# A change to a kernel

A Trainium2 kernel in raw Bass. Each change is traced through the code before it is run; then its result is given, and at the end why.

## The inputs

From the reference program:

~~~python
kernel_name = 'mk_perceiver_d1_seqx_r4_c2b384'
~~~

The reference program's inputs, by name, type and shape:

~~~text
x: float32 [32, 32, 256]
ctx_1024: float32 [32, 257, 256]
L0_xattn_Wq: float32 [256, 256]
L0_xattn_bq: float32 [256]
L0_xattn_Wk: float32 [256, 256]
L0_xattn_bk: float32 [256]
L0_xattn_Wv: float32 [256, 256]
L0_xattn_bv: float32 [256]
L0_attn_Wq: float32 [256, 1024]
L0_attn_Wk: float32 [256, 1024]
L0_attn_Wv: float32 [256, 1024]
L0_attn_Wo: float32 [1024, 256]
L0_attn_W_feat: float32 [64, 128]
L0_ffn_w1: float32 [1024, 256]
L0_ffn_w2: float32 [256, 1024]
~~~

## The kernel

This version passes the check below. Parts that the changes do not touch are left out, as marked.

~~~python
from contextlib import ExitStack
import concourse.bass as bass
import numpy as np
from concourse import mybir
F32 = mybir.dt.float32
F32R = mybir.dt.float32r
BF16 = mybir.dt.bfloat16
ALU = mybir.AluOpType
ACT = mybir.ActivationFunctionType
AX = mybir.AxisListType
P = 128
B, T, D = 32, 32, 256
L = 257
NG = B * T // P
BG = P // T
DC = D // P
H, HD, NF = 16, 64, 128
E = H * HD
PAIRS = H // 2
HALF = NG // 2
TOK = HALF * P
VW = HD + 1
HID = 4 * D
HC = HID // P
LN_EPS, DEN_EPS, Q_EPS = 1e-5, 1e-6, 1e-5
ROUND = 12582912.0
CB = 3
def build(nc, x, ctx, ctxT, xWq, bq, xWk, bk, xWvT, bv, aWq, aWk, aWv, aWo, Wf, w1T, w2T,
          ident_d, mask_d, seq_d, out):
    with ExitStack() as stack:
        def sem(name):
            return stack.enter_context(nc.semaphore(name))
        def bank(name, shape, dt=F32):
            return stack.enter_context(nc.psum_tensor(name, shape, dt))
# ... lines 35 to 37 left out
            def __init__(self, at):
                self.at = at
            def take(self, name, shape, dt=F32):
                t = nc.alloc_sbuf_tensor_at(name, shape, dt, offset=self.at)
                self.at += (int(np.prod(shape[1:])) * size[dt] + 31) // 32 * 32
                return t
# ... lines 44 to 49 left out
        w2q = keep.take("w2q", [P, HC, D], BF16)
        ident = keep.take("ident", [P, P])
# ... lines 52 to 55 left out
        ones = keep.take("ones", [P, P])
# ... lines 57 to 63 left out
        sm = keep.take("sm", [P, 8, NG])
        wsum = keep.take("wsum", [P, 8])
# ... lines 66 to 72 left out
        wv_hi = keep_v.take("wv_hi", [P, DC, E], F32R)
        wv_lo = keep_v.take("wv_lo", [P, DC, E], F32R)
# ... lines 75 to 79 left out
        z = Region(ctx_at)
        y = z.take("y", [P, NG, E])
        wo = z.take("wo", [P, HC, D])
        work_at = max(end_ctx, z.at)
        z = Region(work_at)
        wv_raw = z.take("wv_raw", [P, DC, E])
        w1_raw = z.take("w1_raw", [P, DC, HID])
        w2_raw = w1_raw
        xwq = z.take("xwq", [P, DC, D])
        xwk = z.take("xwk", [P, DC, D])
        xwv = z.take("xwv", [P, DC, D])
        bvb = z.take("bvb", [P, D])
        m_hi = z.take("m_hi", [P, DC, D], F32R)
        m_lo = z.take("m_lo", [P, DC, D], F32R)
        xwv_hi = z.take("xwv_hi", [P, DC, D], F32R)
        xwv_lo = z.take("xwv_lo", [P, DC, D], F32R)
        v1b = z.take("v1b", [P, D + 2])
        xn = z.take("xn", [P, HALF, D])
        xT_hi = z.take("xT_hi", [P, DC, TOK], F32R)
        xT_lo = z.take("xT_lo", [P, DC, TOK], F32R)
        qkT = [z.take(f"qkT{i}", [P, DC, TOK]) for i in range(2)]
        prob = [z.take(f"prob{i}", [P, L + 3]) for i in range(2)]
        plast = [z.take(f"plast{i}", [P, BG]) for i in range(2)]
        pT = z.take("pT", [P, 2, P])
        pTl = z.take("pTl", [P, P])
        cl = z.take("cl", [P, NG, D])
        av = z.take("av", [P, D])
        avT_hi = z.take("avT_hi", [P, DC, P], F32R)
        avT_lo = z.take("avT_lo", [P, DC, P], F32R)
        xn2 = [z.take(f"xn2_{i}", [P, D]) for i in range(2)]
        z2 = Region(work_at)
        X = [[[z2.take(f"X{h}{t}{hd}", [P, TOK]) for hd in range(2)] for t in range(2)] for h in range(2)]
# ... lines 112 to 124 left out
        top = max(z.at, z2.at, z3.at)
        assert top <= nc.sbuf_usable_end, (top, nc.sbuf_usable_end)
        b0, b1, b2, b3 = (bank(f"b{i}", [P, 512]) for i in range(4))
        b45 = bank("b45", [P, 2, 512])
        b67 = bank("b67", [P, 2, 512])
        b4, b5, b6, b7 = b45[:, 0, :], b45[:, 1, :], b67[:, 0, :], b67[:, 1, :]
        ld_x = [sem(f"ld_x{i}") for i in range(2)]
        ld_c, ld_small, ld_wv, ld_xwv, ld_w1, ld_w2, ld_qk, ld_wo, ld_cl = (
            sem(n) for n in ("ld_consts", "ld_small", "ld_wv", "ld_xwv", "ld_w1", "ld_w2",
                             "ld_qk", "ld_wo", "ld_cl"))
        ld_cT = [sem(f"ld_cT{i}") for i in range(CB)]
        ld_cn = [sem(f"ld_cn{i}") for i in range(CB)]
        stored = [sem(f"stored{i}") for i in range(2)]
        dve_step = sem("dve_step")
        setup_mm, setup_cp, setup_pool, setup_dve = (sem(n) for n in ("setup_mm", "setup_cp", "setup_pool", "setup_dve"))
        split1, w_sum, w_bc, w_scale, w_quant = (
            sem(n) for n in ("split1", "w_sum", "w_bc", "w_scale", "w_quant"))
        ln_var = [sem(f"ln_var{i}") for i in range(3)]
        ln_rstd = [sem(f"ln_rstd{i}") for i in range(3)]
        ln_out = [sem(f"ln_out{i}") for i in range(3)]
        t_sum = sem("t_sum")
        xT_mm, xT_h, xT_l = sem("xT_mm"), sem("xT_h"), sem("xT_l")
        qk_mm, qk_cp = sem("qk_mm"), sem("qk_cp")
        sc_mm, sc_bias, sc_exp, pl_cp = sem("sc_mm"), sem("sc_bias"), sem("sc_exp"), sem("pl_cp")
        pT_mm, pT_cp, pTl_cp = sem("pT_mm"), sem("pT_cp"), sem("pTl_cp")
        av_mm, av_cp, avT_mm, avT_h, avT_l = (sem(n) for n in ("av_mm", "av_cp", "avT_mm", "avT_h", "avT_l"))
# ... lines 151 to 166 left out
        def _(sp):
            def load_ctx(g):
                if g >= CB:
                    sp.wait_ge(sc_mm, g - CB + 1)
                sp.dma_start(cT[g % CB][:], ctxT[:, BG * g:BG * (g + 1), :].rearrange(
                    "(c p) b k -> p c b k", p=P)).then_inc(ld_cT[g % CB], 16)
                if g >= CB:
                    sp.wait_ge(av_mm, g - CB + 1)
                sp.dma_start(cn[g % CB][:], ctx[BG * g:BG * (g + 1), 0:2 * P, :].rearrange(
                    "b (p c) d -> p b c d", c=2)).then_inc(ld_cn[g % CB], 16)
            def load_pair(p):
                for t, w in enumerate((aWq, aWk)):
                    sp.dma_start(wp_raw[:, t], w.rearrange("(c p) n -> p c n", p=P)[:, :, bass.ds(p * P, P)]
                                 ).then_inc(ld_qk, 16)
            for h in range(2):
                sp.dma_start(res[:, HALF * h:HALF * (h + 1), :], x.rearrange("(g p) d -> p g d", p=P)[
                    :, HALF * h:HALF * (h + 1), :]).then_inc(ld_x[h], 16)
            sp.dma_start(xwq[:], xWq.rearrange("(c p) d -> p c d", p=P)).then_inc(ld_small, 16)
            sp.dma_start(xwk[:], xWk.rearrange("(c p) d -> p c d", p=P)).then_inc(ld_small, 16)
            sp.dma_start(bqk[:, 0, :], bq).then_inc(ld_small, 16)
            sp.dma_start(bqk[:, 1, :], bk).then_inc(ld_small, 16)
            sp.dma_start(ident[:], ident_d).then_inc(ld_c, 16)
            sp.dma_start(mask[:], mask_d).then_inc(ld_c, 16)
            sp.dma_start(seq_of[:], seq_d).then_inc(ld_c, 16)
            sp.dma_start(feat[0][0:HD, :], Wf).then_inc(ld_c, 16)
            sp.dma_start(feat[1][HD:P, :], Wf).then_inc(ld_c, 16)
            load_ctx(0)
            sp.dma_start(cl[0:BG, :, :], ctx[:, 2 * P, :].rearrange("(g b) d -> b g d", b=BG)).then_inc(ld_cl, 16)
            sp.dma_start(xwv[:], xWvT.rearrange("(c p) d -> p c d", p=P)).then_inc(ld_xwv, 16)
            sp.dma_start(bvb[:], bv.rearrange("(a d) -> a d", a=1).broadcast_to([P, D])).then_inc(ld_xwv, 16)
            load_ctx(1)
            sp.dma_start(wv_raw[:], aWv.rearrange("(c p) n -> p c n", p=P)).then_inc(ld_wv, 16)
            load_ctx(2)
            sp.dma_start(w1_raw[:], w1T.rearrange("(c p) n -> p c n", p=P)).then_inc(ld_w1, 16)
            load_ctx(3)
            load_ctx(4)
            load_ctx(5)
            load_ctx(6)
            load_ctx(7)
            sp.wait_ge(w_quant, 1)
            sp.dma_start(w2_raw[:].rearrange("p c n -> p (c n)").rearrange("p (c n) -> p c n", c=HC),
                         w2T.rearrange("(c p) n -> p c n", p=P)).then_inc(ld_w2, 16)
            load_pair(0)
            sp.wait_ge(av_mm, NG)
            sp.dma_start(wo[:], aWo.rearrange("(c p) n -> p c n", p=P)).then_inc(ld_wo, 16)
            with sp.Fori(1, PAIRS) as p:
                sp.wait_ge(w_split, p * 4)
                load_pair(p)
            outv = out.rearrange("(g p) d -> g p d", p=P)
            for g in range(NG):
                sp.wait_ge(fin_r, g + 1)
                sp.dma_start(outv[g], fin[g % 2][:]).then_inc(stored[g % 2], 16)
            for s in stored:
                sp.wait_ge(s, 16 * NG // 2)
        @block.gpsimd
        def _(pool):
            nc.gpsimd.memset(ones[:], 1.0).then_inc(setup_pool, 1)
            nc.gpsimd.memset(va[:, :, :, HD:VW], 1.0).then_inc(setup_pool, 1)
            pool.wait_ge(setup_dve, 1)
            for h in range(2):
                pool.wait_ge(ln_var[0], h + 1)
                nc.gpsimd.tensor_tensor(lnr[:, 0, HALF * h:HALF * (h + 1)], lnv[:, 0, HALF * h:HALF * (h + 1)],
                                        mh[:, 0:HALF], ALU.pow).then_inc(ln_rstd[0], 1)
            def add_bias(g):
                pool.wait_ge(ln_out[0], g + 1)
                if g == 0:
                    pool.wait_ge(ld_xwv, 32)
                nc.gpsimd.tensor_tensor(res[:, g, :], res[:, g, :], bvb[:], ALU.add).then_inc(setup_pool, 1)
            def rstd(n, g):
                pool.wait_ge(ln_var[n], g + 1)
                nc.gpsimd.tensor_tensor(lnr[:, n, g:g + 1], lnv[:, n, g:g + 1], mh[:, 0:1],
                                        ALU.pow).then_inc(ln_rstd[n], 1)
            add_bias(0)
            pool.wait_ge(ld_xwv, 32)
            nc.gpsimd.tensor_copy(xwv_hi[:], xwv[:]).then_inc(split1, 1)
            pool.wait_ge(split1, 1)
            nc.gpsimd.tensor_tensor(xwv_lo[:], xwv[:], xwv_hi[:].bitcast(F32), ALU.subtract).then_inc(split1, 1)
            add_bias(1)
            pool.wait_ge(ld_wv, 16)
            nc.gpsimd.tensor_copy(wv_hi[:], wv_raw[:]).then_inc(split1, 1)
            pool.wait_ge(split1, 3)
            nc.gpsimd.tensor_tensor(wv_lo[:], wv_raw[:], wv_hi[:].bitcast(F32), ALU.subtract).then_inc(split1, 1)
            for g in range(NG):
                if g + 2 < NG:
                    add_bias(g + 2)
                rstd(1, g)
            def split_pair(p, waits):
                if waits is not None:
                    pool.wait_ge(a_mm, waits)
                pool.wait_ge(ld_qk, p * 32 + 32)
                ones_c = ones[:].rearrange("p (c n) -> p c n", c=1).broadcast_to([P, DC, P])
                for t in range(2):
                    nc.gpsimd.tensor_tensor(wp_hi[:, t], wp_raw[:, t], ones_c, ALU.mult).then_inc(w_split, 1)
                for t in range(2):
                    pool.wait_ge(w_split, p * 4 + 1 + t)
                    nc.gpsimd.tensor_tensor(wp_lo[:, t], wp_raw[:, t], wp_hi[:, t].bitcast(F32),
                                            ALU.subtract).then_inc(w_split, 1)
            split_pair(0, None)
            with pool.Fori(1, PAIRS) as p:
                split_pair(p, p * 4)
            def round_a(g):
                pool.wait_ge(a_scale, g + 1)
                if g >= 1:
                    pool.wait_ge(aq_r, g)
                nc.gpsimd.tensor_scalar(xr3[:], xn3[:], qsc[:, 2, g:g + 1], ROUND, ALU.mult, ALU.add).then_inc(ar_r, 1)
            def round_h(g):
                pool.wait_ge(h_scale, g + 1)
                if g >= 1:
                    pool.wait_ge(hq_r, g)
                nc.gpsimd.tensor_scalar(hr[:], hid[g % 2][:], qsc[:, 6, g:g + 1], ROUND, ALU.mult,
                                        ALU.add).then_inc(hr_r, 1)
            for i in range(NG + 2):
                if 0 <= i - 2 < NG:
# ... lines 280 to 284 left out
        def _(act):
            def copy(dst, src):
                return nc.scalar.activation(dst, src, ACT.Copy)
            def xT(g):
                act.wait_ge(xT_mm, g + 1)
                if g == HALF:
                    act.wait_ge(qk_mm, 2)
                copy(xT_hi[:, :, (g % HALF) * P:(g % HALF + 1) * P], (b6, b7)[g % 2][:, 0:D].rearrange(
                    "p (c n) -> p c n", c=DC)).then_inc(xT_h, 1)
            def qk(h):
                for c in range(DC):
                    act.wait_ge(qk_mm, 2 * h + c + 1)
                    if h == 0 and c == 0:
                        act.wait_ge(setup_cp, 4)
                    nc.scalar.activation(qkT[h][:, c, :], (b0, b2)[c][:], ACT.Identity,
                                         bias=bqk[:, 2, c:c + 1]).then_inc(qk_cp, 1)
            def exp(g):
                act.wait_ge(sc_bias, g + 1)
                if g >= 2:
                    act.wait_ge(pT_mm, g - 1)
                    act.wait_ge(pl_cp, g - 1)
                nc.scalar.activation(prob[g % 2][:, 0:L], b1[:, 0:L], ACT.Exp, bias=sm[:, 2, g:g + 1],
                                     accum_out=sm[:, 3, g:g + 1]).then_inc(sc_exp, 1)
            def pTc(g):
                act.wait_ge(pT_mm, g + 1)
                if g >= 1:
                    act.wait_ge(av_mm, g)
                copy(pT[:], b3[:, 0:2 * P]).then_inc(pT_cp, 1)
            def avT(g):
                act.wait_ge(avT_mm, g + 1)
                if g >= 1:
                    act.wait_ge(wv_mm, g)
                copy(avT_hi[:], b5[:, 0:D]).then_inc(avT_h, 1)
            def nT(g):
                act.wait_ge(nT_mm, g + 1)
                copy(nT_hi[:, :, g * P:(g + 1) * P], b7[:, 0:D]).then_inc(nT_h, 1)
            def vcopy(g, hh):
                act.wait_ge(v_mm, 2 * g + hh + 1)
                if g == 0:
                    act.wait_ge(setup_pool, 2)
                copy(va[:, g, hh * 8:hh * 8 + 8, 0:HD], (b2[:], b6)[hh].rearrange("p (h d) -> p h d", d=HD)
                     ).then_inc(v_cp, 1)
            def weight_sum(n, raw, junk_out, load):
                act.wait_ge(load, 16)
                nc.scalar.activation(junk_out, raw, ACT.Abs, accum_out=wsum[:, n:n + 1]).then_inc(w_sum, 1)
            for h in range(2):
                for g in range(HALF * h, HALF * (h + 1)):
                    xT(g)
                qk(h)
            for i in range(NG + 4):
                if 0 <= i - 4 < NG:
                    nT(i - 4)
                if 0 <= i - 2 < NG:
                    avT(i - 2)
                if i < NG:
                    exp(i)
                if 0 <= i - 4 < NG:
                    vcopy(i - 4, 0)
                if 0 <= i - 1 < NG:
                    pTc(i - 1)
                if 0 <= i - 4 < NG:
                    vcopy(i - 4, 1)
                if i == 4:
                    weight_sum(0, w1_raw[:], w1q[:], ld_w1)
                if i == 10:
                    weight_sum(1, w2_raw[:], w2q[:].rearrange("p c n -> p (c n)").rearrange(
                        "p (c n) -> p c n", c=DC), ld_w2)
            def squares(s, h, war):
                for t in range(2):
                    act.wait_ge(a_mm, s * 2 + 1 + t)
                    if t == 0 and war is not None:
                        act.wait_ge(f_mm, war)
                    for hd in range(2):
                        o = HD * (1 - hd)
                        nc.scalar.activation(X[h][t][hd][o:o + HD, :], (b0, b1)[t][HD * hd:HD * hd + HD, :],
                                             ACT.Square).then_inc(x_sq, 1)
            def features(s, h, war):
                if war is not None:
                    act.wait_ge(s_mm, war)
                for k in range(4):
                    act.wait_ge(f_mm, s * 4 + 1 + k)
                    nc.scalar.activation(phi[h][k % 2][k // 2][:], (b2, b3)[k % 2][:], ACT.Exp).then_inc(f_exp, 1)
            act.wait_ge(split1, 4)
            squares(0, 0, None)
            squares(1, 1, None)
            features(0, 0, None)
            with act.Fori(1, PAIRS) as p:
                squares(p * 2, 0, p * 8 - 4)
                features(p * 2 - 1, 1, p * 2 - 1)
# ... lines 374 to 376 left out
            def yTc(g):
                act.wait_ge(yT_mm, 2 * g + 1)
                if g >= 2:
                    act.wait_ge(o_mm, g - 1)
                copy(yT[g % 2][:, 0:4, :], b0[:]).then_inc(yT_a, 1)
            def cast_a(g):
                act.wait_ge(ar_r, g + 1)
                if g >= 1:
                    act.wait_ge(aqT_mm, g)
                nc.scalar.activation(aq[:], xr3[:], ACT.Copy, bias=-ROUND).then_inc(aq_r, 1)
            def aqTc(g):
                act.wait_ge(aqT_mm, g + 1)
                if g >= 1:
                    act.wait_ge(h_mm, 2 * g)
                copy(aqT[:], b3[:].bitcast(BF16)[:, 0:D]).then_inc(aqT_cp, 1)
# ... lines 392 to 399 left out
            def cast_h(g):
                act.wait_ge(hr_r, g + 1)
                if g >= 1:
                    act.wait_ge(hqT_mm, g)
                nc.scalar.activation(hq[:], hr[:], ACT.Copy, bias=-ROUND).then_inc(hq_r, 1)
            def hqTc(g):
                act.wait_ge(hqT_mm, g + 1)
                if g >= 1:
                    act.wait_ge(f2_mm, g)
                copy(hqT[:], b6.bitcast(BF16)).then_inc(hqT_cp, 1)
# ... lines 410 to 424 left out
        def _(dve):
            count = [0]
            def link(ins):
                count[0] += 1
                ins.then_inc(dve_step, 1)
                dve.wait_ge(dve_step, count[0])
            def mark(ins):
                count[0] += 1
                ins.then_inc(dve_step, 1)
            def settle():
                dve.wait_ge(dve_step, count[0])
            def stats(n, g0, g1):
                for g in range(g0, g1):
                    mark(nc.vector.bn_stats(lns[:, n, g, :], res[:, g, :]))
                settle()
                for g in range(g0, g1):
                    mark(nc.vector.bn_aggr(lnm[:, n, g, :], lns[:, n, g, :]))
                settle()
                nc.vector.tensor_scalar(lnv[:, n, g0:g1], lnm[:, n, g0:g1, 1], LN_EPS, None,
                                        ALU.add).then_inc(ln_var[n], 1)
            def normalise(dst, n, g):
                dve.wait_ge(ln_rstd[n], g // HALF + 1 if n == 0 else g + 1)
                return nc.vector.tensor_scalar(dst, res[:, g, :], lnm[:, n, g, 0:1], lnr[:, n, g:g + 1],
                                               ALU.subtract, ALU.mult)
            def x_norm(g):
                if g >= HALF:
                    dve.wait_ge(xT_mm, g - HALF + 1)
                    dve.wait_ge(t_sum, g - HALF + 1)
                normalise(xn[:, g % HALF, :], 0, g).then_inc(ln_out[0], 1)
            def xT(g):
                dve.wait_ge(xT_h, g + 1)
                if g == HALF:
                    dve.wait_ge(qk_mm, 2)
                at = slice((g % HALF) * P, (g % HALF + 1) * P)
                nc.vector.tensor_tensor(xT_lo[:, :, at], (b6, b7)[g % 2][:, 0:D].rearrange("p (c n) -> p c n", c=DC),
                                        xT_hi[:, :, at].bitcast(F32), ALU.subtract).then_inc(xT_l, 1)
            def t_dot(g):
                dve.wait_ge(ln_out[0], g + 1)
                if g >= 1:
                    dve.wait_ge(t_sum, g)
                nc.vector.tensor_tensor_reduce(av[:], xn[:, g % HALF, :], v1b[:, 0:D], 1.0, 0.0, ALU.mult,
                                               ALU.add, sm[:, 6, g:g + 1]).then_inc(t_sum, 1)
            nc.vector.memset(mh[:], -0.5).then_inc(setup_dve, 1)
            nc.vector.memset(feat[0][HD:P, :], -0.5).then_inc(setup_dve, 1)
            nc.vector.memset(feat[1][0:HD, :], -0.5).then_inc(setup_dve, 1)
            dve.wait_ge(ld_x[0], 16)
            stats(0, 0, HALF)
# ... lines 472 to 475 left out
            dve.wait_ge(ld_c, 80)
            nc.vector.tensor_copy(identb[:], ident[:]).then_inc(setup_cp, 1)
            dve.wait_ge(setup_mm, 1)
            nc.vector.tensor_copy(m_hi[:], b4.rearrange("p (c d) -> p c d", c=DC)).then_inc(setup_cp, 1)
            dve.wait_ge(setup_cp, 2)
            nc.vector.tensor_tensor(m_lo[:], b4.rearrange("p (c d) -> p c d", c=DC), m_hi[:].bitcast(F32),
                                    ALU.subtract).then_inc(setup_cp, 1)
            dve.wait_ge(setup_mm, 2)
            nc.vector.tensor_copy(bqk[:, 2, :], b5[:, 260:260 + 2 * DC].rearrange("p (c t) -> p c t", c=DC)[:, :, 0]
                                  ).then_inc(setup_cp, 1)
            nc.vector.tensor_copy(v1b[:], b5[:, 0:D + 2]).then_inc(setup_cp, 1)
            for g in range(HALF):
                xT(g)
            dve.wait_ge(setup_cp, 5)
            for g in range(HALF):
                t_dot(g)
            for g in range(HALF, NG):
                x_norm(g)
            for g in range(HALF, NG):
                xT(g)
            for g in range(HALF, NG):
                t_dot(g)
            dve.wait_ge(t_sum, NG)
            link(nc.vector.tensor_scalar(sm[:, 5, :], sm[:, 6, :], v1b[:, D:D + 1], None, ALU.add))
            def pTlc(g):
                dve.wait_ge(pT_cp, g + 1)
                if g >= 1:
                    dve.wait_ge(av_mm, g)
                nc.vector.tensor_copy(pTl[0:BG, :], b3[0:BG, 2 * P:3 * P]).then_inc(pTl_cp, 1)
            def avT(g):
                dve.wait_ge(avT_h, g + 1)
                if g >= 1:
                    dve.wait_ge(wv_mm, g)
                nc.vector.tensor_tensor(avT_lo[:], b5[:, 0:D], avT_hi[:].bitcast(F32),
                                        ALU.subtract).then_inc(avT_l, 1)
            def softmax_bias(g):
                dve.wait_ge(sc_mm, g + 1)
                link(nc.vector.tensor_reduce(sm[:, 0, g:g + 1], b1[:, 0:L], AX.X, ALU.max))
                link(nc.vector.tensor_tensor(sm[:, 1, g:g + 1], sm[:, 0, g:g + 1], sm[:, 5, g:g + 1], ALU.add))
                nc.vector.tensor_tensor(sm[:, 2, g:g + 1], sm[:, 5, g:g + 1], sm[:, 1, g:g + 1],
                                        ALU.subtract).then_inc(sc_bias, 1)
            def avc(g):
                dve.wait_ge(av_mm, g + 1)
                if g >= 1:
                    dve.wait_ge(avT_mm, g)
                nc.vector.tensor_scalar(av[:], b4[:, 0:D], sm[:, 4, g:g + 1], None, ALU.mult).then_inc(av_cp, 1)
            def x1(g):
                dve.wait_ge(wv_mm, g + 1)
                dve.wait_ge(setup_pool, 3 + g)
                nc.vector.tensor_tensor(res[:, g, :], b0[:, 0:D], res[:, g, :], ALU.add).then_inc(x1_cp, 1)
            def x2_norm(g):
                if g >= 2:
                    dve.wait_ge(nT_mm, g - 1)
                normalise(xn2[g % 2][:], 1, g).then_inc(ln_out[1], 1)
            def nT(g):
                dve.wait_ge(nT_h, g + 1)
                nc.vector.tensor_tensor(nT_lo[:, :, g * P:(g + 1) * P], b7[:, 0:D].rearrange("p (c n) -> p c n", c=DC),
                                        nT_hi[:, :, g * P:(g + 1) * P].bitcast(F32), ALU.subtract).then_inc(nT_l, 1)
            def plastc(g):
                dve.wait_ge(sc_exp, g + 1)
                if g >= 2:
                    dve.wait_ge(pT_mm, g - 1)
                nc.vector.tensor_scalar(plast[g % 2][:], seq_of[:], prob[g % 2][:, L - 1:L], None,
                                        ALU.mult).then_inc(pl_cp, 1)
                mark(nc.vector.reciprocal(sm[:, 4, g:g + 1], sm[:, 3, g:g + 1]))
            def weight_scale(n):
                dve.wait_ge(w_bc, n + 1)
                nc.vector.tensor_scalar(wsum[:, 2 + n:3 + n], b5[:, 510:511], 1.0 / (D * HID), Q_EPS,
                                        ALU.mult, ALU.max).then_inc(w_scale, 1)
            def quantise_w(n, raw, dst):
                dve.wait_ge(w_scale, n + 1)
                mark(nc.vector.tensor_scalar(wsum[:, 4:5], wsum[:, 2 + n:3 + n], 0.5, None, ALU.mult))
                link(nc.vector.tensor_scalar(wsum[:, 5:6], wsum[:, 2 + n:3 + n], -0.5, None, ALU.mult))
                link(nc.vector.tensor_scalar(dst, raw, wsum[:, 5:6], None, ALU.is_lt))
                nc.vector.scalar_tensor_tensor(out=dst, in0=raw, scalar=wsum[:, 4:5], in1=dst,
                                               op0=ALU.is_gt, op1=ALU.subtract).then_inc(w_quant, 1)
            for i in range(NG + 5):
                if i == 5 or i == 11:
                    weight_scale(0 if i == 5 else 1)
                if 0 <= i - 2 < NG:
                    settle()
                    avc(i - 2)
                if 0 <= i - 4 < NG:
                    nT(i - 4)
                if i < NG:
                    softmax_bias(i)
                if 0 <= i - 2 < NG:
                    avT(i - 2)
                if i < NG:
                    plastc(i)
                if 0 <= i - 2 < NG:
                    x1(i - 2)
                if 0 <= i - 1 < NG:
                    pTlc(i - 1)
                if 0 <= i - 2 < NG:
                    dve.wait_ge(x1_cp, i - 1)
                    stats(1, i - 2, i - 1)
                    x2_norm(i - 2)
                if i == 5:
                    quantise_w(0, w1_raw[:].rearrange("p c n -> p (c n)"), w1q[:].rearrange("p c n -> p (c n)"))
                if i == 11:
                    quantise_w(1, w2_raw[:].rearrange("p c n -> p (c n)"), w2q[:].rearrange("p c n -> p (c n)"))
            def copies(s, h, war):
                for t in range(2):
                    dve.wait_ge(x_sq, s * 4 + 2 + 2 * t)
                    if t == 0 and war is not None:
                        dve.wait_ge(f_mm, war)
                    for hd in range(2):
                        o = HD * hd
                        nc.vector.tensor_copy(X[h][t][hd][o:o + HD, :], (b0, b1)[t][o:o + HD, :]).then_inc(x_cp, 1)
            def masked(s, h):
                dve.wait_ge(s_mm, s + 1)
                mb = mask[:].rearrange("p (a n) -> p a n", a=1).broadcast_to([P, 2 * HALF, P])
                nc.vector.tensor_tensor(smk[h][:].rearrange("p a (g n) -> p (a g) n", n=P),
                                        b45[:].rearrange("p a (g n) -> p (a g) n", n=P), mb,
                                        ALU.mult).then_inc(s_mask, 1)
            def outputs(s, h, pair):
                dve.wait_ge(n_mm, s + 1)
# ... lines 594 to 617 left out
            def yTc(g):
                dve.wait_ge(yT_mm, 2 * g + 2)
                if g >= 2:
                    dve.wait_ge(o_mm, g - 1)
                nc.vector.tensor_copy(yT[g % 2][:, 4:8, :].rearrange("p c n -> p (c n)"), b1[:]).then_inc(yT_d, 1)
            def x2(g):
                dve.wait_ge(o_mm, g + 1)
                nc.vector.tensor_tensor(res[:, g, :], b2[:, 0:D], res[:, g, :], ALU.add).then_inc(x2_cp, 1)
                dve.wait_ge(x2_cp, g + 1)
                stats(2, g, g + 1)
            def scales(k, n, g, ready):
                link(nc.vector.tensor_scalar(qsc[:, k + 1, g:g + 1], qsc[:, k, g:g + 1], Q_EPS, 1.0 / 127.0,
                                             ALU.max, ALU.mult))
                nc.vector.reciprocal(qsc[:, k + 2, g:g + 1], qsc[:, k + 1, g:g + 1]).then_inc(ready, 1)
                nc.vector.tensor_scalar(qsc[:, k + 3, g:g + 1], qsc[:, k + 1, g:g + 1], wsum[:, 2 + n:3 + n],
                                        None, ALU.mult).then_inc(out_scale[n], 1)
            def quant_a(g):
                if g >= 1:
                    dve.wait_ge(ar_r, g)
                normalise(xn3[:], 2, g).then_inc(ln_out[2], 1)
                dve.wait_ge(ln_out[2], g + 1)
                link(nc.vector.tensor_reduce(qsc[:, 0, g:g + 1], xn3[:], AX.X, ALU.max, apply_absolute_value=True))
                scales(0, 0, g, a_scale)
            def quant_h(g):
                dve.wait_ge(h_act, 2 * g + 2)
                link(nc.vector.tensor_reduce(qsc[:, 4, g:g + 1], hid[g % 2][:], AX.X, ALU.max,
                                             apply_absolute_value=True))
                scales(4, 1, g, h_scale)
            def final(g):
                dve.wait_ge(f2_mm, g + 1)
                dve.wait_ge(out_scale[1], g + 1)
                if g >= 2:
                    dve.wait_ge(stored[g % 2], 16 * (g // 2))
                nc.vector.scalar_tensor_tensor(out=fin[g % 2][:], in0=b7[:, 0:D], scalar=qsc[:, 7, g:g + 1],
                                               in1=res[:, g, :], op0=ALU.mult, op1=ALU.add).then_inc(fin_r, 1)
# ... lines 653 to 665 left out
        def _(pe):
            def three(acc, l_hi, l_lo, r_hi, r_lo, first, last):
                pe.matmul(acc, l_hi, r_lo, start=first, stop=False)
                pe.matmul(acc, l_lo, r_hi, start=False, stop=False)
                return pe.matmul(acc, l_hi, r_hi, start=False, stop=last)
# ... lines 671 to 686 left out
            mm.then_inc(setup_mm, 1)
            def xT(g):
                pe.wait_ge(ln_out[0], g + 1)
                if g == 0:
                    pe.wait_ge(ld_c, 80)
                if g >= 2:
                    pe.wait_ge(xT_l, g - 1)
                for c in range(DC):
                    mm = pe.transpose((b6, b7)[g % 2][:, c * P:(c + 1) * P], xn[:, g % HALF, c * P:(c + 1) * P], ident[:])
                mm.then_inc(xT_mm, 1)
            def qk(h):
                pe.wait_ge(xT_l, HALF * (h + 1))
                if h == 0:
                    pe.wait_ge(setup_cp, 3)
                for m in range(DC):
                    if h == 1:
                        pe.wait_ge(qk_cp, m + 1)
                    for c in range(DC):
                        mm = three((b0, b2)[m][:], m_hi[:, c, m * P:(m + 1) * P], m_lo[:, c, m * P:(m + 1) * P],
                                   xT_hi[:, c, :], xT_lo[:, c, :], c == 0, c == DC - 1)
                    mm.then_inc(qk_mm, 1)
            def scores(g):
                if g == 0:
                    pe.wait_ge(qk_cp, 4)
                pe.wait_ge(ld_cT[g % CB], 16 * (g // CB + 1))
                if g >= 1:
                    pe.wait_ge(sc_exp, g)
                for c in range(DC):
                    for b in range(BG):
                        at = (g % HALF) * P + T * b
                        mm = pe.matmul(b1[T * b:T * (b + 1), 0:L], qkT[g // HALF][:, c, at:at + T],
                                       cT[g % CB][:, c, b, :], start=(c == 0), stop=(c == DC - 1))
                mm.then_inc(sc_mm, 1)
            def pTt(g):
                pe.wait_ge(pl_cp, g + 1)
                if g >= 1:
                    pe.wait_ge(pTl_cp, g)
                for c in range(2):
                    pe.transpose(b3[:, c * P:(c + 1) * P], prob[g % 2][:, c:2 * P:2], ident[:])
                pe.transpose(b3[0:BG, 2 * P:3 * P], plast[g % 2][:], ident[:]).then_inc(pT_mm, 1)
            def avm(g):
                pe.wait_ge(pT_cp, g + 1)
                pe.wait_ge(pTl_cp, g + 1)
                pe.wait_ge(ld_cn[g % CB], 16 * (g // CB + 1))
                if g == 0:
                    pe.wait_ge(ld_cl, 16)
                if g >= 1:
                    pe.wait_ge(av_cp, g)
                pe.matmul(b4[:, 0:D], pTl[0:BG, :], cl[0:BG, g, :], start=True, stop=False, skip_group_check=True)
                for c in range(2):
                    for b in range(BG):
                        mm = pe.matmul(b4[T * b:T * (b + 1), 0:D], pT[:, c, T * b:T * (b + 1)],
                                       cn[g % CB][:, b, c, :], start=False, stop=(c == 1), skip_group_check=True)
                mm.then_inc(av_mm, 1)
            def avTt(g):
                pe.wait_ge(av_cp, g + 1)
                if g == 0:
                    pe.wait_ge(setup_cp, 5)
                if g >= 1:
                    pe.wait_ge(avT_l, g)
                if g == 3:
                    pe.wait_ge(w_scale, 1)
                for c in range(DC):
                    mm = pe.transpose(b5[:, c * P:(c + 1) * P], av[:, c * P:(c + 1) * P], ident[:])
                mm.then_inc(avT_mm, 1)
            def wv(g):
                pe.wait_ge(avT_l, g + 1)
                if g == 0:
                    pe.wait_ge(split1, 2)
                if g >= 1:
                    pe.wait_ge(x1_cp, g)
                for c in range(DC):
                    mm = three(b0[:, 0:D], avT_hi[:, c, :], avT_lo[:, c, :], xwv_hi[:, c, :], xwv_lo[:, c, :],
                               c == 0, c == DC - 1)
                mm.then_inc(wv_mm, 1)
            def nT(g):
                pe.wait_ge(ln_out[1], g + 1)
                if g >= 1:
                    pe.wait_ge(nT_l, g)
                for c in range(DC):
                    mm = pe.transpose(b7[:, c * P:(c + 1) * P], xn2[g % 2][:, c * P:(c + 1) * P], ident[:])
                mm.then_inc(nT_mm, 1)
            def values(g, hh):
                pe.wait_ge(nT_l, g + 1)
                if g == 0:
                    pe.wait_ge(split1, 4)
                if g >= 1:
                    pe.wait_ge(v_cp, 2 * g + hh - 1)
                for c in range(DC):
                    mm = three((b2[:], b6)[hh], nT_hi[:, c, g * P:(g + 1) * P], nT_lo[:, c, g * P:(g + 1) * P],
                               wv_hi[:, c, 512 * hh:512 * (hh + 1)], wv_lo[:, c, 512 * hh:512 * (hh + 1)],
                               c == 0, c == DC - 1)
                mm.then_inc(v_mm, 1)
            def weight_scale(n):
                pe.wait_ge(w_sum, n + 1)
                pe.matmul(b5[:, 510:512], ones[:], wsum[:, n:n + 1].broadcast_to([P, 2]), start=True,
                          stop=True).then_inc(w_bc, 1)
            for h in range(2):
                for g in range(HALF * h, HALF * (h + 1)):
                    xT(g)
                qk(h)
            for i in range(NG + 4):
                if i < NG:
                    scores(i)
                if 0 <= i - 2 < NG:
                    avTt(i - 2)
                if 0 <= i - 4 < NG:
                    values(i - 4, 0)
                if 0 <= i - 2 < NG:
                    wv(i - 2)
                if 0 <= i - 1 < NG:
                    pTt(i - 1)
                if 0 <= i - 4 < NG:
                    values(i - 4, 1)
                if 0 <= i - 1 < NG:
                    avm(i - 1)
                if 0 <= i - 3 < NG:
                    nT(i - 3)
                if i == 4:
                    weight_scale(0)
                if i == 10:
                    weight_scale(1)
            def project(s, h):
                for t in range(2):
                    for c in range(DC):
                        mm = three((b0, b1)[t][:], wp_hi[:, t, c, :], wp_lo[:, t, c, :],
                                   nT_hi[:, c, TOK * h:TOK * (h + 1)], nT_lo[:, c, TOK * h:TOK * (h + 1)],
                                   c == 0, c == DC - 1)
                    mm.then_inc(a_mm, 1)
            def exponents(s, h, first=False):
                pe.wait_ge(x_cp, s * 4 + 4)
                pe.wait_ge(x_sq, s * 4 + 4)
                for k in range(4):
                    if not (first and k < 2):
                        pe.wait_ge(f_exp, s * 4 + k - 1)
                    pe.matmul((b2, b3)[k % 2][:], feat[k // 2][:], X[h][k % 2][k // 2][:], start=True,
                              stop=True).then_inc(f_mm, 1)
            def attention(s, h, first=False):
                pe.wait_ge(f_exp, s * 4 + 4)
# ... lines 826 to 885 left out
            def aqTt(g):
                pe.wait_ge(aq_r, g + 1)
                if g >= 1:
                    pe.wait_ge(aqT_cp, g)
                for c in range(DC):
                    mm = pe.transpose(b3[:].bitcast(BF16)[:, c * P:(c + 1) * P], aq[:, c * P:(c + 1) * P], identb[:])
                mm.then_inc(aqT_mm, 1)
# ... lines 893 to 931 left out
def kernel(**inputs):
# ... lines 933 to 950 left out
    for name, v in data.items():
        v = np.ascontiguousarray(v)
        arrays[f"in_{name}"] = v
        args[name] = nc.dram_tensor(f"in_{name}", v.shape, F32, kind="ExternalInput").ap()
    args["out"] = nc.dram_tensor("out", (B * T, D), F32, kind="ExternalOutput").ap()
# ... lines 956 to 959 left out
~~~

## The check

Each version is built for the chip and then run in the instruction-level simulator with its race detector on. The run must end, and the outputs must be finite and agree with the reference within bounds. A version can fail by a data race, a semaphore race, a deadlock, NaN or inf, wrong values, a read of memory that it has not written, or a refusal by the build. The simulator fills memory that was never written with NaN and refuses most reads of bytes that still belong to an earlier tile. The race detector takes semaphore waits and drains, with what follows from them, as order. Queue order serves between TensorE's matmuls and transposes, except in the row-tile case below; on another engine it does not order a compute instruction's write after an earlier compute instruction's read, whatever the distance. It also counts as data races, when nothing orders them, two engines on one PSUM bank and 32-partition quadrant, reads included; two matmuls from different row tiles of one tiling mode into one bank and quadrant; and two Pool instructions in which different Q7 cores both read or both write the same 16 partitions, the cores being counted from each operand's start partition. A wait on an engine's compute instruction covers its earlier compute instructions. Most reads of SBUF or PSUM bytes last written under another tensor's name are refused, padding included.

## Change 1, to the kernel above

~~~diff
--- before.py
+++ after.py
@@ -83,8 +83,6 @@
         work_at = max(end_ctx, z.at)
         z = Region(work_at)
         wv_raw = z.take("wv_raw", [P, DC, E])
-        w1_raw = z.take("w1_raw", [P, DC, HID])
-        w2_raw = w1_raw
         xwq = z.take("xwq", [P, DC, D])
         xwk = z.take("xwk", [P, DC, D])
         xwv = z.take("xwv", [P, DC, D])
@@ -95,6 +93,9 @@
         xwv_lo = z.take("xwv_lo", [P, DC, D], F32R)
         v1b = z.take("v1b", [P, D + 2])
         xn = z.take("xn", [P, HALF, D])
+        zw = Region(z.at)
+        w1_raw = zw.take("w1_raw", [P, DC, HID])
+        w2_raw = zw.take("w2_raw", [P, HC, D])
         xT_hi = z.take("xT_hi", [P, DC, TOK], F32R)
         xT_lo = z.take("xT_lo", [P, DC, TOK], F32R)
         qkT = [z.take(f"qkT{i}", [P, DC, TOK]) for i in range(2)]
@@ -102,6 +103,7 @@
         plast = [z.take(f"plast{i}", [P, BG]) for i in range(2)]
         pT = z.take("pT", [P, 2, P])
         pTl = z.take("pTl", [P, P])
+        assert z.at >= zw.at
         cl = z.take("cl", [P, NG, D])
         av = z.take("av", [P, D])
         avT_hi = z.take("avT_hi", [P, DC, P], F32R)
@@ -128,6 +130,10 @@
         b45 = bank("b45", [P, 2, 512])
         b67 = bank("b67", [P, 2, 512])
         b4, b5, b6, b7 = b45[:, 0, :], b45[:, 1, :], b67[:, 0, :], b67[:, 1, :]
+        def xT_bank(g):
+            return b7 if g in (1, 3) else b6
+        def qk_bank(h, c):
+            return ((b0, b2), (b2, b6))[h][c][:, :]
         ld_x = [sem(f"ld_x{i}") for i in range(2)]
         ld_c, ld_small, ld_wv, ld_xwv, ld_w1, ld_w2, ld_qk, ld_wo, ld_cl = (
             sem(n) for n in ("ld_consts", "ld_small", "ld_wv", "ld_xwv", "ld_w1", "ld_w2",
@@ -137,6 +143,7 @@
         stored = [sem(f"stored{i}") for i in range(2)]
         dve_step = sem("dve_step")
         setup_mm, setup_cp, setup_pool, setup_dve = (sem(n) for n in ("setup_mm", "setup_cp", "setup_pool", "setup_dve"))
+        wv_split = sem("wv_split")
         split1, w_sum, w_bc, w_scale, w_quant = (
             sem(n) for n in ("split1", "w_sum", "w_bc", "w_scale", "w_quant"))
         ln_var = [sem(f"ln_var{i}") for i in range(3)]
@@ -195,17 +202,13 @@
             sp.dma_start(xwv[:], xWvT.rearrange("(c p) d -> p c d", p=P)).then_inc(ld_xwv, 16)
             sp.dma_start(bvb[:], bv.rearrange("(a d) -> a d", a=1).broadcast_to([P, D])).then_inc(ld_xwv, 16)
             load_ctx(1)
+            load_ctx(2)
             sp.dma_start(wv_raw[:], aWv.rearrange("(c p) n -> p c n", p=P)).then_inc(ld_wv, 16)
-            load_ctx(2)
+            for g in range(3, NG):
+                load_ctx(g)
+            sp.wait_ge(sc_mm, NG)
             sp.dma_start(w1_raw[:], w1T.rearrange("(c p) n -> p c n", p=P)).then_inc(ld_w1, 16)
-            load_ctx(3)
-            load_ctx(4)
-            load_ctx(5)
-            load_ctx(6)
-            load_ctx(7)
-            sp.wait_ge(w_quant, 1)
-            sp.dma_start(w2_raw[:].rearrange("p c n -> p (c n)").rearrange("p (c n) -> p c n", c=HC),
-                         w2T.rearrange("(c p) n -> p c n", p=P)).then_inc(ld_w2, 16)
+            sp.dma_start(w2_raw[:], w2T.rearrange("(c p) n -> p c n", p=P)).then_inc(ld_w2, 16)
             load_pair(0)
             sp.wait_ge(av_mm, NG)
             sp.dma_start(wo[:], aWo.rearrange("(c p) n -> p c n", p=P)).then_inc(ld_wo, 16)
@@ -242,10 +245,6 @@
             pool.wait_ge(split1, 1)
             nc.gpsimd.tensor_tensor(xwv_lo[:], xwv[:], xwv_hi[:].bitcast(F32), ALU.subtract).then_inc(split1, 1)
             add_bias(1)
-            pool.wait_ge(ld_wv, 16)
-            nc.gpsimd.tensor_copy(wv_hi[:], wv_raw[:]).then_inc(split1, 1)
-            pool.wait_ge(split1, 3)
-            nc.gpsimd.tensor_tensor(wv_lo[:], wv_raw[:], wv_hi[:].bitcast(F32), ALU.subtract).then_inc(split1, 1)
             for g in range(NG):
                 if g + 2 < NG:
                     add_bias(g + 2)
@@ -289,14 +288,14 @@
                 act.wait_ge(xT_mm, g + 1)
                 if g == HALF:
                     act.wait_ge(qk_mm, 2)
-                copy(xT_hi[:, :, (g % HALF) * P:(g % HALF + 1) * P], (b6, b7)[g % 2][:, 0:D].rearrange(
+                copy(xT_hi[:, :, (g % HALF) * P:(g % HALF + 1) * P], xT_bank(g)[:, 0:D].rearrange(
                     "p (c n) -> p c n", c=DC)).then_inc(xT_h, 1)
             def qk(h):
                 for c in range(DC):
                     act.wait_ge(qk_mm, 2 * h + c + 1)
                     if h == 0 and c == 0:
                         act.wait_ge(setup_cp, 4)
-                    nc.scalar.activation(qkT[h][:, c, :], (b0, b2)[c][:], ACT.Identity,
+                    nc.scalar.activation(qkT[h][:, c, :], qk_bank(h, c), ACT.Identity,
                                          bias=bqk[:, 2, c:c + 1]).then_inc(qk_cp, 1)
             def exp(g):
                 act.wait_ge(sc_bias, g + 1)
@@ -327,28 +326,32 @@
             def weight_sum(n, raw, junk_out, load):
                 act.wait_ge(load, 16)
                 nc.scalar.activation(junk_out, raw, ACT.Abs, accum_out=wsum[:, n:n + 1]).then_inc(w_sum, 1)
-            for h in range(2):
-                for g in range(HALF * h, HALF * (h + 1)):
-                    xT(g)
-                qk(h)
+            for g in range(HALF):
+                xT(g)
+            qk(0)
             for i in range(NG + 4):
                 if 0 <= i - 4 < NG:
                     nT(i - 4)
+                if 0 <= i - 1 < NG:
+                    pTc(i - 1)
                 if 0 <= i - 2 < NG:
                     avT(i - 2)
+                if i < HALF:
+                    xT(HALF + i)
                 if i < NG:
                     exp(i)
+                if i == 2:
+                    act.wait_ge(ld_wv, 16)
+                    copy(wv_hi[:], wv_raw[:]).then_inc(wv_split, 1)
                 if 0 <= i - 4 < NG:
                     vcopy(i - 4, 0)
-                if 0 <= i - 1 < NG:
-                    pTc(i - 1)
-                if 0 <= i - 4 < NG:
                     vcopy(i - 4, 1)
-                if i == 4:
+                if i == HALF - 1:
+                    qk(1)
+                if i == 9:
                     weight_sum(0, w1_raw[:], w1q[:], ld_w1)
                 if i == 10:
-                    weight_sum(1, w2_raw[:], w2q[:].rearrange("p c n -> p (c n)").rearrange(
-                        "p (c n) -> p c n", c=DC), ld_w2)
+                    weight_sum(1, w2_raw[:], w2q[:], ld_w2)
             def squares(s, h, war):
                 for t in range(2):
                     act.wait_ge(a_mm, s * 2 + 1 + t)
@@ -364,7 +367,7 @@
                 for k in range(4):
                     act.wait_ge(f_mm, s * 4 + 1 + k)
                     nc.scalar.activation(phi[h][k % 2][k // 2][:], (b2, b3)[k % 2][:], ACT.Exp).then_inc(f_exp, 1)
-            act.wait_ge(split1, 4)
+            act.wait_ge(w_quant, 2)
             squares(0, 0, None)
             squares(1, 1, None)
             features(0, 0, None)
@@ -456,7 +459,7 @@
                 if g == HALF:
                     dve.wait_ge(qk_mm, 2)
                 at = slice((g % HALF) * P, (g % HALF + 1) * P)
-                nc.vector.tensor_tensor(xT_lo[:, :, at], (b6, b7)[g % 2][:, 0:D].rearrange("p (c n) -> p c n", c=DC),
+                nc.vector.tensor_tensor(xT_lo[:, :, at], xT_bank(g)[:, 0:D].rearrange("p (c n) -> p c n", c=DC),
                                         xT_hi[:, :, at].bitcast(F32), ALU.subtract).then_inc(xT_l, 1)
             def t_dot(g):
                 dve.wait_ge(ln_out[0], g + 1)
@@ -489,14 +492,12 @@
             dve.wait_ge(setup_cp, 5)
             for g in range(HALF):
                 t_dot(g)
-            for g in range(HALF, NG):
-                x_norm(g)
-            for g in range(HALF, NG):
-                xT(g)
-            for g in range(HALF, NG):
-                t_dot(g)
-            dve.wait_ge(t_sum, NG)
-            link(nc.vector.tensor_scalar(sm[:, 5, :], sm[:, 6, :], v1b[:, D:D + 1], None, ALU.add))
+            def t_bias(h):
+                dve.wait_ge(t_sum, HALF * (h + 1))
+                link(nc.vector.tensor_scalar(sm[:, 5, HALF * h:HALF * (h + 1)], sm[:, 6, HALF * h:HALF * (h + 1)],
+                                             v1b[:, D:D + 1], None, ALU.add))
+            t_bias(0)
+            x_norm(HALF)
             def pTlc(g):
                 dve.wait_ge(pT_cp, g + 1)
                 if g >= 1:
@@ -540,7 +541,7 @@
                 mark(nc.vector.reciprocal(sm[:, 4, g:g + 1], sm[:, 3, g:g + 1]))
             def weight_scale(n):
                 dve.wait_ge(w_bc, n + 1)
-                nc.vector.tensor_scalar(wsum[:, 2 + n:3 + n], b5[:, 510:511], 1.0 / (D * HID), Q_EPS,
+                nc.vector.tensor_scalar(wsum[:, 2 + n:3 + n], b5[:, 508 + 2 * n:509 + 2 * n], 1.0 / (D * HID), Q_EPS,
                                         ALU.mult, ALU.max).then_inc(w_scale, 1)
             def quantise_w(n, raw, dst):
                 dve.wait_ge(w_scale, n + 1)
@@ -549,29 +550,38 @@
                 link(nc.vector.tensor_scalar(dst, raw, wsum[:, 5:6], None, ALU.is_lt))
                 nc.vector.scalar_tensor_tensor(out=dst, in0=raw, scalar=wsum[:, 4:5], in1=dst,
                                                op0=ALU.is_gt, op1=ALU.subtract).then_inc(w_quant, 1)
-            for i in range(NG + 5):
-                if i == 5 or i == 11:
-                    weight_scale(0 if i == 5 else 1)
+            for i in range(NG + 4):
+                if i >= 10:
+                    weight_scale(i - 10)
                 if 0 <= i - 2 < NG:
                     settle()
                     avc(i - 2)
                 if 0 <= i - 4 < NG:
                     nT(i - 4)
+                if 0 <= i - 1 < NG:
+                    pTlc(i - 1)
+                if 0 <= i - 2 < NG:
+                    avT(i - 2)
+                if i < HALF:
+                    xT(HALF + i)
                 if i < NG:
                     softmax_bias(i)
-                if 0 <= i - 2 < NG:
-                    avT(i - 2)
-                if i < NG:
                     plastc(i)
                 if 0 <= i - 2 < NG:
                     x1(i - 2)
-                if 0 <= i - 1 < NG:
-                    pTlc(i - 1)
-                if 0 <= i - 2 < NG:
                     dve.wait_ge(x1_cp, i - 1)
                     stats(1, i - 2, i - 1)
                     x2_norm(i - 2)
-                if i == 5:
+                if i < HALF:
+                    t_dot(HALF + i)
+                    if i < HALF - 1:
+                        x_norm(HALF + i + 1)
+                    else:
+                        t_bias(1)
+                if i == 2:
+                    dve.wait_ge(wv_split, 1)
+                    nc.vector.tensor_tensor(wv_lo[:], wv_raw[:], wv_hi[:].bitcast(F32), ALU.subtract).then_inc(wv_split, 1)
+                if i == 10:
                     quantise_w(0, w1_raw[:].rearrange("p c n -> p (c n)"), w1q[:].rearrange("p c n -> p (c n)"))
                 if i == 11:
                     quantise_w(1, w2_raw[:].rearrange("p c n -> p (c n)"), w2q[:].rearrange("p c n -> p (c n)"))
@@ -690,9 +700,9 @@
                 if g == 0:
                     pe.wait_ge(ld_c, 80)
                 if g >= 2:
-                    pe.wait_ge(xT_l, g - 1)
+                    pe.wait_ge(xT_l, g - 1 if g < HALF else g)
                 for c in range(DC):
-                    mm = pe.transpose((b6, b7)[g % 2][:, c * P:(c + 1) * P], xn[:, g % HALF, c * P:(c + 1) * P], ident[:])
+                    mm = pe.transpose(xT_bank(g)[:, c * P:(c + 1) * P], xn[:, g % HALF, c * P:(c + 1) * P], ident[:])
                 mm.then_inc(xT_mm, 1)
             def qk(h):
                 pe.wait_ge(xT_l, HALF * (h + 1))
@@ -700,14 +710,14 @@
                     pe.wait_ge(setup_cp, 3)
                 for m in range(DC):
                     if h == 1:
-                        pe.wait_ge(qk_cp, m + 1)
+                        pe.wait_ge(qk_cp, 2)
                     for c in range(DC):
-                        mm = three((b0, b2)[m][:], m_hi[:, c, m * P:(m + 1) * P], m_lo[:, c, m * P:(m + 1) * P],
+                        mm = three(qk_bank(h, m), m_hi[:, c, m * P:(m + 1) * P], m_lo[:, c, m * P:(m + 1) * P],
                                    xT_hi[:, c, :], xT_lo[:, c, :], c == 0, c == DC - 1)
                     mm.then_inc(qk_mm, 1)
             def scores(g):
-                if g == 0:
-                    pe.wait_ge(qk_cp, 4)
+                if g == 0 or g == HALF:
+                    pe.wait_ge(qk_cp, 2 * (g // HALF) + 2)
                 pe.wait_ge(ld_cT[g % CB], 16 * (g // CB + 1))
                 if g >= 1:
                     pe.wait_ge(sc_exp, g)
@@ -744,8 +754,6 @@
                     pe.wait_ge(setup_cp, 5)
                 if g >= 1:
                     pe.wait_ge(avT_l, g)
-                if g == 3:
-                    pe.wait_ge(w_scale, 1)
                 for c in range(DC):
                     mm = pe.transpose(b5[:, c * P:(c + 1) * P], av[:, c * P:(c + 1) * P], ident[:])
                 mm.then_inc(avT_mm, 1)
@@ -769,7 +777,8 @@
             def values(g, hh):
                 pe.wait_ge(nT_l, g + 1)
                 if g == 0:
-                    pe.wait_ge(split1, 4)
+                    pe.wait_ge(wv_split, 2)
+                    pe.wait_ge(qk_cp, 4)
                 if g >= 1:
                     pe.wait_ge(v_cp, 2 * g + hh - 1)
                 for c in range(DC):
@@ -779,33 +788,36 @@
                 mm.then_inc(v_mm, 1)
             def weight_scale(n):
                 pe.wait_ge(w_sum, n + 1)
-                pe.matmul(b5[:, 510:512], ones[:], wsum[:, n:n + 1].broadcast_to([P, 2]), start=True,
+                if n == 1:
+                    pe.wait_ge(w_scale, 1)
+                pe.matmul(b5[:, 508 + 2 * n:510 + 2 * n], ones[:], wsum[:, n:n + 1].broadcast_to([P, 2]), start=True,
                           stop=True).then_inc(w_bc, 1)
-            for h in range(2):
-                for g in range(HALF * h, HALF * (h + 1)):
-                    xT(g)
-                qk(h)
+            for g in range(HALF):
+                xT(g)
+            qk(0)
             for i in range(NG + 4):
+                if 0 <= i - 1 < NG:
+                    pTt(i - 1)
+                if 0 <= i - 2 < NG:
+                    avTt(i - 2)
                 if i < NG:
                     scores(i)
-                if 0 <= i - 2 < NG:
-                    avTt(i - 2)
+                if i < HALF:
+                    xT(HALF + i)
                 if 0 <= i - 4 < NG:
                     values(i - 4, 0)
                 if 0 <= i - 2 < NG:
                     wv(i - 2)
                 if 0 <= i - 1 < NG:
-                    pTt(i - 1)
+                    avm(i - 1)
                 if 0 <= i - 4 < NG:
                     values(i - 4, 1)
-                if 0 <= i - 1 < NG:
-                    avm(i - 1)
+                if i == HALF - 1:
+                    qk(1)
                 if 0 <= i - 3 < NG:
                     nT(i - 3)
-                if i == 4:
-                    weight_scale(0)
-                if i == 10:
-                    weight_scale(1)
+                if i == 9 or i == 10:
+                    weight_scale(i - 9)
             def project(s, h):
                 for t in range(2):
                     for c in range(DC):
~~~

### Trace

1. Hunks in order.
- `w1_raw`, `w2_raw` move to `zw`, over the buffers after `xn`; an assert bounds `zw.at`.
- `xT_bank`: b7 for g 1 and 3, else b6. `qk_bank`: (b0,b2), then (b2,b6). New `wv_split`.
- SP: w1 and w2 loads follow `sc_mm` ≥ NG; the `w_quant` wait goes.
- Pool: the wv split leaves.
- ACT: second-half `xT` and `qk(1)` enter the loop, wv_hi copy at i=2, weight sums at 9 and 10, `w_quant` 2 before `squares`.
- DVE: `t_bias` per half, `xT`/`t_dot` of groups 4..7 and `x_norm` of groups 5..7 inside the loop, wv_lo at i=2, weight scales at 10 and 11, `pTlc` earlier.
- PE: `xT(4+i)` in the loop, `qk(1)` at i=3, `weight_scale` at 9 and 10 in b5 columns 508 and 510, altered waits.

2. Space. NG=8, HALF=4, TOK=512. `w1_raw` is 2·1024·4 = 8192 bytes and `w2_raw` 8·256·4 = 8192. Beneath lie `xT_hi` 4096, `xT_lo` 4096, two `qkT` at 4096: 16384, exactly the overlay. `prob` begins past it, so the assert holds and z shrinks by 8192.

3. Are those bytes free when the DMA lands? `sp.wait_ge(sc_mm, NG)` follows scores(7), behind `qk(1)` on PE and `qk_cp` 4 on ACT. DVE's read of `xT_hi` is covered by `xT_l` 8, which `qk(1)` awaits. Both are then read under their own names, after `ld_w1` and `ld_w2`. Closed. The placement of wp_raw is not printed, so whether its load without the `w_quant` wait matters is left open.

4. Later overlays by `X`. ACT now awaits `w_quant` 2, which follows DVE's reads of both raw weights and of `wv_raw`. DVE `copies` await `x_sq`, behind the same wait. `bvb` is covered since x1(7) awaited `setup_pool` 10. No conflict on these.

5. Banks b6 and b7. PE xT(4) awaits `xT_l` 4; xT(5) awaits 5; xT(7) awaits 7, so each rewrite of b6 follows DVE's read, which itself follows ACT's through `xT_h`. `qk(1)` awaits `xT_l` 8 and `qk_cp` 2, freeing b6 and b2. `values(0, …)` awaits `qk_cp` 4. nT(0) at i=3 writes b7, last read before `xT_l` 4. All ordered.

6. b5 at i=9. Could `weight_scale(0)` write column 508 while avT(7) reads columns 0:256? wv(7) in that trip waits for `avT_l` 8 before it, which stands behind `avT_h` 8. The second matmul has `pe.wait_ge(w_scale, 1)`, so DVE's read of 508 is finished. Column 508+2n matches on both sides.

7. Deadlock, trip 0: x_norm(4) precedes the loop, so xT(4) has `ln_out` 5; ACT xT(4), exp(0); DVE xT(4), softmax_bias(0), plastc(0), t_dot(4), x_norm(5). Trip 3: PE pTt(2), avTt(1), scores(3), xT(7), wv(1), avm(2), qk(1), nT(0). DVE avc(1) needs `av_mm` 2 from PE's trip 2; ACT qk(1) follows exp(3). Trip 9: PE needs `w_sum` 1, and ACT needs the DMA after `sc_mm` 8, given in trip 7. Every wait is supplied by earlier work.

8. wv split. ACT writes `wv_hi` after `ld_wv`; DVE awaits `wv_split` 1, then writes `wv_lo`; PE awaits 2. The increments are ordered. ACT may write F32R with a copy just as it does `xT_hi`. `split1` now reaches 2, and only 2 is awaited in the printed lines.

9. `av` has two uses: the junk output of `t_dot` and the output of `avc`. Formerly all `t_dot` calls ended with `dve.wait_ge(t_sum, NG)` before any `avc`. Does the interleaved loop keep them apart?
First, avTt's read against a later t_dot. In i=2 avc(0) writes `av`, avTt(0) reads it, then DVE's avT(0) awaits `avT_h` 1, which follows `avT_mm` 1. t_dot(6) comes later, so it cannot overwrite before the read. That direction is ordered; t_dot(6) also awaits `t_sum` 6, and avc(0) is ordered before it through the same chain.

10. The other direction: t_dot(5) in i=1, then avc(0) in i=2. DVE in between: x_norm(6), waiting `xT_mm` 3 and `t_sum` 3; then `settle()`, whose last counted step is the reciprocal of plastc(1), issued before t_dot(5); then avc(0) with `dve.wait_ge(av_mm, g + 1)` = 1. Its `avT_mm` wait is absent at g=0.
Does `av_mm` 1 imply t_dot(5)? avm(0) runs in PE trip 1, after pTt(0) (`pl_cp` 1), scores(1) (`sc_exp` 1) and xT(5) (`ln_out` ≥ 6, from x_norm(5) at the end of trip 0; `xT_l` 5). It also awaits `pT_cp` 1 and `pTl_cp` 1, the latter incremented before t_dot(5). The strongest DVE point is x_norm(5) or pTlc(0), both earlier than t_dot(5). `t_sum` 6 is first awaited by t_dot(6), after avc(0).
So two DVE writes of all of `av` are separated by queue order alone.

11. It repeats. t_dot(6) ends trip 2; avc(1) in trip 3 awaits `av_mm` 2 and `avT_mm` 1. avm(1) follows xT(6), needing `ln_out` 7 (x_norm(6), trip 1). The `settle()` covers stats(1, 0, 1) only, ahead of t_dot(6). Uncovered again. avc(2) is safe, as t_bias(1) awaits `t_sum` 8.

12. Does queue order suffice on DVE? The check takes semaphore waits and drains as order and grants queue order between TensorE's matmuls and transposes, except in the row-tile case. `t_dot` itself carries `dve.wait_ge(t_sum, g)`, whose only printed purpose is to separate successive writes of `av`; avc lacks it. The Trainium skill's VectorE page says its DRAIN is a start-to-start gap and not a data-visibility fence.

13. `wsum[:, 4:6]` rewritten by quantise_w(1): `w_scale` 2 comes from a DVE instruction issued after quantise_w(0), so its wait covers the earlier reads.
The half-width `t_bias` is linked before any softmax_bias uses its columns.

14. Weighing: values, liveness, banks and overlays hold in the printed code. The remaining fault is the unordered write pair on `av`, t_dot(5) then avc(0), present on every schedule and met in the third trip. The forecast is a data race, with some doubt whether same-engine write pairs are counted.

Verdict before the run: it fails with a data race (chance of passing: 24 in 100).

### Result

The version failed with a data race.

~~~text
RaceCondition: Single-core race (core 0)
WRITE(av_110) without proper synchronization with prior op WRITE(av_110) which is DVE instruction #61, but this WRITE is only synchronized with DVE instructions through #60.
Prior Instruction I-908 : DVE TENSOR_TENSOR_REDUCE wait:S[t_sum]>=5 out=[dt.float32@av_110_set:[[256, 128], [1, 256]], dt.float32@sm_69_set+53:[[64, 128], [1, 1]]] in=[dt.float32@xn_96_set+256:[[1024, 128], [1, 256]], dt.float32@v1b_95_set:[[258, 128], [1, 256]], 0, 1] isa_opcode=174 verify=True op_name=TENSOR_TENSOR_REDUCE rd1_en=True subdim=0 shape=CustomDveShape.TTSS imm2=0.0 row=1 perf_max=0 stateful=False 
Current Instruction I-915 : DVE TensorScalarPtr wait:S[av_mm]>=1 out=[dt.float32@av_110_set:[[256, 128], [1, 256]]] in=[dt.float32@b45_set:[[1024, 128], [1, 256]], dt.float32@sm_69_set+32:[[64, 128], [1, 1]]] op0=AluOpType.mult reverse0=False op1=AluOpType.bypass reverse1=False apply_transpose=False is_tensor_scalar_addr=False is_scalar_tensor_tensor=False is_tensor_tensor_scan=False negate_second_output=False  update:S[av_cp]++1
~~~

## Trying a fix

Steps 10 and 11 found this fault. I-908, DVE #61 with `t_sum`>=5, is `t_dot(5)`; I-915 with `av_mm`>=1 is `avc(0)`, ordered only through #60. `avc(0)` needs `t_sum` 6 and `avc(1)` needs 7, so the wait belongs in `avc`.

~~~diff
--- before.py
+++ after.py
@@ -518,4 +518,6 @@
             def avc(g):
                 dve.wait_ge(av_mm, g + 1)
+                if g < 2:
+                    dve.wait_ge(t_sum, HALF + 2 + g)
                 if g >= 1:
                     dve.wait_ge(avT_mm, g)
~~~

`avc(0)` now follows completion of `t_dot(5)`, and `avc(1)` that of `t_dot(6)`; later ones stand behind `t_bias(1)`. Both counts come from instructions already issued on the same queue, so no deadlock arises, and no space or bank changes. The reverse direction is held by `avT_h`. The remaining risk is a second fault hidden behind the first, chiefly in the placement of the unprinted buffers such as `wp_raw`, now loaded without the `w_quant` wait. Chance of passing: 85 in 100.

The patched version passed the check.

The run confirms that waits for `t_sum` 6 before `avc(0)` and `t_sum` 7 before `avc(1)` suffice, and that nothing hidden behind the first race fails the check; it did not test the second wait alone, and the patched version was not run on a chip. The patch cures the fault. It gives up only the start of those two `avc` writes beside an unfinished `t_dot`. The printed code shows no further pair on `av` to mend.

## Why change 1 failed

The deciding rule comes from the check and is borne out by the message: the detector wants a semaphore wait or a drain between these two DVE writes of the same bytes, and their queue order does not serve. In the starting kernel `dve.wait_ge(t_sum, NG)` stood before every `avc`.

Harm on a chip is unclear. The Trainium skill calls the VectorE queue strict FIFO and its DRAIN no visibility fence. The stale results it reports there are reads after writes, and one intervening op removed them; this fault is a write after a write, and `x_norm(6)` intervenes.

The trace in hindsight. The verdict was right, and steps 10 and 11 decided it. Both hold.

Step 8 slips in one clause: it says only `split1` 2 is awaited in the printed lines, but Pool still has `pool.wait_ge(split1, 1)` before writing `xwv_lo`. That wait is supplied, so nothing rests on the slip. Step 11 is also loose in saying that `t_dot(6)` ends trip 2: `x_norm(7)` and the `wv_lo` write follow it. Neither awaits `t_sum` 7, so its finding stands.

The result settles the doubt of steps 12 and 14, whether a pair of writes on DVE is counted. Step 11's second pair, `t_dot(6)` then `avc(1)`, was not reached by the failing run; the patched version orders it with its own wait. Step 3 left the placement of `wp_raw` open, as its line is not printed. The patched version still loads it behind `sc_mm` NG, without the `w_quant` wait, and passed.

To carry over. When a phase that used a shared scratch buffer as junk output is interleaved with the loop that also writes that buffer, check each write of one use against the reads and writes of the other, in both directions, for a semaphore wait or a drain, including pairs on one Vector queue, and list what the removed phase-end wait had covered.
